# A change to a kernel

A Trainium2 kernel in raw Bass for eight cores. Each change is traced through the code before it is run; then its result is given, and at the end why.

## The inputs

From the reference program:

~~~python
kernel_name = 'mk_sandwich_d1_jaxref_1024_9a4362'
~~~

The reference program's inputs, by name, type and shape, before any split over the cores:

~~~text
L0_attn_x: float32 [8, 4096, 1024]
L0_attn_W_qkv: float32 [1024, 3072]
L0_attn_W_o: float32 [1024, 1024]
L0_ffn_w1: float32 [4096, 1024]
L0_ffn_b1: float32 [4096]
L0_ffn_w2: float32 [1024, 4096]
L0_ffn_b2: float32 [1024]
L0_ffn_gamma: float32 [1024]
L0_ffn_beta: float32 [1024]
~~~

## The kernel

This version passes the check below. Parts that the changes do not touch are left out, as marked.

~~~python
import numpy as np
import contextlib
import concourse.bass as bass
import concourse.mybir as mybir
from concourse.bass_utils import run_bass_kernel_spmd
F32 = mybir.dt.float32
BF16 = mybir.dt.bfloat16
FP8 = mybir.dt.float8e4
I32 = mybir.dt.int32
AF = mybir.ActivationFunctionType
ALU = mybir.AluOpType
AX = mybir.AxisListType
M32 = 12582912.0
EPS = 1e-5
D = 1024
HID = 4096
NWP = 32
def build(NT=4096):
    T = NT // 128
    assert T == 32
    nc = bass.Bass("TRN2", target_bir_lowering=False)
    x_h = nc.dram_tensor("x", [NT, D], F32, kind="ExternalInput").ap()
    wqkv_h = nc.dram_tensor("w_qkv", [D, 3 * D], F32, kind="ExternalInput").ap()
    wo_h = nc.dram_tensor("w_o", [D, D], F32, kind="ExternalInput").ap()
    w1_h = nc.dram_tensor("w1", [HID, D], F32, kind="ExternalInput").ap()
    b1_h = nc.dram_tensor("b1", [1, HID], F32, kind="ExternalInput").ap()
    w2_h = nc.dram_tensor("w2", [D, HID], F32, kind="ExternalInput").ap()
    b2_h = nc.dram_tensor("b2", [1, D], F32, kind="ExternalInput").ap()
    gamma_h = nc.dram_tensor("gamma", [1, D], F32, kind="ExternalInput").ap()
    beta_h = nc.dram_tensor("beta", [1, D], F32, kind="ExternalInput").ap()
    out_h = nc.dram_tensor("out", [NT, D], F32, kind="ExternalOutput").ap()
    x1_h = nc.dram_tensor("x1s", [NT, D], F32, kind="Internal").ap()
    es = contextlib.ExitStack()
    SB_BYTES = 212768
    arena = es.enter_context(nc.sbuf_tensor("arena", [128, SB_BYTES // 4], F32))
    base = (nc.sbuf_base - SB_BYTES + 31) // 32 * 32
    def at(name, off, shape, dt):
        return nc.alloc_sbuf_tensor_at(name, [128] + shape, dt, offset=base + off).ap()
    O_WQKV = 0
    O_WO = O_WQKV + 49152
    O_W1 = O_WO + 16384
    O_W2 = O_W1 + 32768
    O_X = O_W2 + 32768
    O_H1T = O_X + 16384
    O_H1F = O_H1T + 4096
    O_KT = O_H1F + 4096
    O_KF = O_KT + 4096
    O_QF = O_KF + 4096
    O_QT = O_QF + 4096
    O_V = O_QT + 2048
    O_Y = O_V + 2048
    O_SBD = O_Y + 2048
    O_SC = O_SBD + 2048
    O_KSQ = O_SC + 4096
    O_JUNK = O_KSQ + 4096
    O_PC = O_JUNK + 1024
    O_LT = O_PC + 16384
    O_WQT = O_LT + 4096
    O_MASK = O_WQT + 2048
    O_ONES = O_MASK + 256
    O_B1R = O_ONES + 512
    O_ST = O_B1R + 2048
    assert O_ST + 2048 <= SB_BYTES
    wqkv = at("wqkv", O_WQKV, [8, 3072], BF16)
    wo = at("wo", O_WO, [8, 1024], BF16)
    w1p = at("w1p", O_W1, [4, HID], BF16)
    w1q = w1p.bitcast(FP8).rearrange("p b (n e) -> p b n e", e=2)
    w2p = at("w2p", O_W2, [16, D], BF16)
    w2q = w2p.bitcast(FP8).rearrange("p b (n e) -> p b n e", e=2)
    kst = at("kst", O_W1, [8, 1024], F32)
    wost = at("wost", O_W2, [8, 1024], F32)
    xs = at("xs", O_X, [4, 1024], F32)
    h1t = at("h1t", O_H1T, [2, 1024], BF16)
    h1f = at("h1f", O_H1F, [2, 8, 128], BF16)
    kt = at("kt", O_KT, [2, 1024], BF16)
    kf = at("kf", O_KF, [2, 8, 128], BF16)
    qf = at("qf", O_QF, [2, 8, 128], BF16)
    qt = at("qt", O_QT, [1024], BF16)
    vt = at("vt", O_V, [1024], BF16)
    yf = at("yf", O_Y, [8, 128], BF16)
    sbd = at("sbd", O_SBD, [8, 128], BF16)
    scT = at("scT", O_SC, [2, 8, 128], BF16)
    ksq = at("ksq", O_KSQ, [1024], F32)
    junk = at("junk", O_JUNK, [512], BF16)
    pc = at("pc", O_PC, [4, 1024], F32)
    lt = at("lt", O_LT, [2, 1024], BF16)
    wqtp = at("wqtp", O_WQT, [2, 512], BF16)
    wqt = wqtp.bitcast(FP8).rearrange("p i (n e) -> p i n e", e=2)
    mask = at("mask", O_MASK, [128], BF16)
    ones = at("ones", O_ONES, [128], F32)
    b1r = at("b1r", O_B1R, [1024], BF16)
    st = at("st", O_ST, [512], F32)
    iid = at("iid", O_KSQ, [128], I32)
# ... lines 94 to 100 left out
    zb = at("zb", O_WQKV + 40960, [2, 1024], F32)
    gam = at("gam", O_PC, [1024], F32)
    bet = at("bet", O_PC + 4096, [1024], F32)
    b2b = at("b2b", O_PC + 8192, [1024], F32)
    h4 = at("h4", O_PC + 12288, [1024], F32)
    xq1t = [at("xq1t0", O_LT, [1152], BF16), at("xq1t1", O_KSQ, [1152], BF16)]
    xq1f = [at("xq1f0", O_H1T, [9, 128], BF16), at("xq1f1", O_H1F, [9, 128], BF16)]
    _sc = [0]
    def cols(n):
        a = _sc[0]
        _sc[0] += n
        assert _sc[0] <= 512
        return st[:, a:a + n]
    epsv, eps2v = cols(1), cols(1)
    bn1, mv1, sd1, r1, nb1 = cols(12), cols(4), cols(2), cols(2), cols(2)
# ... lines 116 to 120 left out
    acc1, acc2, tot = cols(NWP), cols(NWP), cols(2)
    wm, wms, th, nth = cols(2), cols(2), cols(2), cols(2)
# ... lines 123 to 125 left out
    def c1(ap, i):
        return ap[:, i:i + 1]
    PP = [es.enter_context(nc.psum_tensor(f"pp{i}", [128, 1024], F32)) for i in range(3)]
    PZ = es.enter_context(nc.psum_tensor("pz", [128, 1024], F32))
    PM = PZ[:, 0:512]
    PSS = PZ[:, 512:1024]
    def nK(t):
        return 0 if t == 0 else 3 + 7 * (t - 1)
    def nQ(t):
        return 1 if t == 0 else 3 + 7 * (t - 1) + 3
    def nV(t):
        return 2 if t == 0 else 3 + 7 * (t - 1) + 5
    def nSC(t, g):
        return 3 + 7 * t + 1 + g
    def nY(t):
        return 3 + 7 * t + 4
    def nWO(t):
        return 3 + 7 * t + 6
    def nF(t, s):
        if t == 0:
            return 3 + 7 * (T - 1) + (0, 3, 5, 7)[s]
        return 3 + 7 * T + 1 + 4 * (t - 1) + s
    def pair(n):
        return PP[n % 3]
    def half(n, h):
        return PP[n % 3][:, h * 512:(h + 1) * 512]
    def sem(name):
        return es.enter_context(nc.semaphore(name))
    s_fr = [sem(f"pair_emptied{i}") for i in range(3)]
    def emptied(n, h=1):
        return 2 * (n // 3) + 1 + h
    def before(n, h=1):
        return 2 * (n // 3) - 1 + h
# ... lines 159 to 163 left out
    s_qld, s_vld = sem("wq_loaded"), sem("wv_loaded")
    s_kc, s_osum, s_oc = sem("wk_centred"), sem("wo_summed"), sem("wo_centred")
# ... lines 166 to 170 left out
    s_sd2, s_bn3, s_sd3 = sem("ln2_sd"), sem("ln3_stats"), sem("ln3_sd")
    s_ksq, s_ksr, s_ksd = sem("k_squares"), sem("k_sums"), sem("k_sd")
    s_h1tp = [sem(f"h1_transposed{i}") for i in range(2)]
    s_ktp = [sem(f"k_transposed{i}") for i in range(2)]
    s_qtp = [sem(f"q_transposed{i}") for i in range(2)]
    s_K, s_Q, s_V = sem("pe_k"), sem("pe_q"), sem("pe_v")
    s_sc, s_Y, s_upd, s_wo = sem("pe_scores"), sem("pe_y"), sem("pe_state"), sem("pe_wo")
    s_S = sem("state_out")
    s_wld = [sem(f"piece_loaded{i}") for i in range(4)]
    s_abs, s_lt, s_q = sem("piece_summed"), sem("piece_lt"), sem("piece_quantized")
    s_wtp = [sem(f"piece_transposed{i}") for i in range(2)]
    s_tot, s_mm, s_th = sem("w_total"), sem("pe_w_mean"), sem("w_threshold")
    s_gbl = [sem(f"affine_loaded{i}") for i in range(3)]
    s_xq1 = sem("xq1")
    s_xq1tp = [sem(f"xq1_transposed{i}") for i in range(2)]
    s_f1, s_f2 = sem("pe_ffn1"), sem("pe_ffn2")
    s_xq2 = sem("xq2")
    s_xq2tp = [sem(f"xq2_transposed{i}") for i in range(4)]
    s_z, s_bn5, s_sd5, s_r5, s_zn, s_out = (sem("z_out"), sem("ln5_stats"), sem("ln5_sd"),
                                            sem("ln5_r"), sem("zn"), sem("out_ready"))
    plan = [[] for _ in range(T)]
    todo = ([("sum", 0, j) for j in range(NWP)], [("sum", 1, j) for j in range(NWP)],
            [("quant", 0, j) for j in range(NWP)] + [("quant", 1, j) for j in range(NWP)])
    for i in range(T):
        if i < 8:
            plan[i] = todo[0][4 * i:4 * i + 4]
        elif i < 16:
            plan[i] = todo[1][4 * (i - 8):4 * (i - 8) + 4] + todo[2][2 * (i - 9):2 * (i - 8)] * (i >= 9)
        else:
            plan[i] = todo[2][14 + 4 * (i - 16):18 + 4 * (i - 16)]
    pieces = [p for row in plan for p in row]
    assert len(pieces) == 4 * NWP
    place = {p: q for q, p in enumerate(pieces)}
    nsum = [sum(1 for p in pieces[:q] if p[0] == "sum") for q in range(len(pieces))]
    nqua = [sum(1 for p in pieces[:q] if p[0] == "quant") for q in range(len(pieces))]
    def piece_src(p):
        j = p[2]
        if p[1] == 0:
            return w1_h[j * 128:(j + 1) * 128, :]
        return (w2_h[(j // 4) * 128:(j // 4 + 1) * 128, :]
                .rearrange("p (e b n) -> p e b n", e=2, b=4)[:, :, j % 4, :])
    es.enter_context(nc.Block())
    def pe_program(PE):
        def proj(u, n, c0, sem_done):
            hf = h1f[:, u % 2]
            for h in range(2):
                if before(n, h) > 0:
                    PE.wait_ge(s_fr[n % 3], before(n, h))
                for kk in range(8):
                    if u == 0 and c0 == 1024 and h == 0:
                        PE.wait_ge(s_kc, kk + 1)
                    mi = PE.matmul(half(n, h), lhsT=hf[:, kk, :],
                                   rhs=wqkv[:, kk, c0 + h * 512:c0 + (h + 1) * 512],
                                   start=(kk == 0), stop=(kk == 7))
                mi.then_inc(sem_done, 1)
        def scores(t, g):
            n = nSC(t, g)
            PE.wait_ge(s_fr[n % 3], before(n))
            for h in range(8 * g, 8 * g + 8):
                par, j = h % 2, h // 2
                a = par * 512 + (j - 4 * g) * 128
                mi = PE.matmul(pair(n)[:, a:a + 128],
                               lhsT=kf[par * 64:par * 64 + 64, t % 2, j, :],
                               rhs=qf[par * 64:par * 64 + 64, t % 2, j, :],
                               start=True, stop=True, tile_position=(par * 64, 0),
                               skip_group_check=True)
            mi.then_inc(s_sc, 1)
        def attend(t):
            n = nY(t)
            PE.wait_ge(s_fr[n % 3], before(n))
            if t == 0:
                PE.wait_ge(s_S0, 1)
            else:
                PE.wait_ge(s_S, 2 * t)
            for j in range(8):
                PE.matmul(pair(n)[:, j * 128:(j + 1) * 128], lhsT=sbd[:, j, :],
                          rhs=qf[:, t % 2, j, :], start=(j % 4 == 0), stop=False,
                          skip_group_check=True)
            PE.wait_ge(s_fr[nV(t) % 3], emptied(nV(t)))
            for g in range(2):
                PE.wait_ge(s_fr[nSC(t, g) % 3], emptied(nSC(t, g)))
                for h in range(8 * g, 8 * g + 8):
                    par, j = h % 2, h // 2
                    mi = PE.matmul(pair(n)[par * 64:par * 64 + 64, j * 128:(j + 1) * 128],
                                   lhsT=vt[:, h * 64:(h + 1) * 64], rhs=scT[:, par, j, :],
                                   start=False, stop=True, tile_position=(0, par * 64),
                                   skip_group_check=True)
                mi.then_inc(s_Y, 1)
        def state(t):
            for h in range(16):
                par, j = h % 2, h // 2
                mi = PE.matmul(PSS[par * 64:par * 64 + 64, j * 64:(j + 1) * 64],
                               lhsT=kt[:, t % 2, h * 64:(h + 1) * 64],
                               rhs=vt[:, h * 64:(h + 1) * 64],
                               start=(t == 0 and h < 2), stop=True,
                               tile_position=(0, par * 64), skip_group_check=True)
            mi.then_inc(s_upd, 1)
        def out_proj(t):
            n = nWO(t)
            PE.wait_ge(s_fr[nY(t) % 3], emptied(nY(t)))
            for h in range(2):
                PE.wait_ge(s_fr[n % 3], before(n, h))
                for kk in range(8):
                    if t == 0 and h == 0:
                        PE.wait_ge(s_oc, kk + 1)
                    mi = PE.matmul(half(n, h), lhsT=yf[:, kk, :],
                                   rhs=wo[:, kk, h * 512:(h + 1) * 512],
                                   start=(kk == 0), stop=(kk == 7))
                mi.then_inc(s_wo, 1)
        def ffn1(t, slabs):
            xf = xq1f[t % 2]
            if 0 in slabs:
                PE.wait_ge(s_xq1tp[t % 2], 16 * (t // 2 + 1))
            for s in slabs:
                n = nF(t, s)
                PE.wait_ge(s_fr[n % 3], before(n))
                for h in range(2):
                    b = 2 * s + h
                    g = b % 4
                    PE.matmul(half(n, h), lhsT=xf[32 * g:32 * g + 4, 8, :],
                              rhs=b1r[32 * g:32 * g + 4, (b // 4) * 512:(b // 4) * 512 + 512],
                              start=True, stop=False, tile_position=(32 * g, 0),
                              skip_group_check=True)
            for s in slabs:
                n = nF(t, s)
                for h in range(2):
                    c0 = (2 * s + h) * 512
                    for kk in range(8):
                        mi = PE.matmul(half(n, h), lhsT=xf[:, kk, :],
                                       rhs=w1q[:, kk % 4, c0:c0 + 512, kk // 4],
                                       start=False, stop=(kk == 7), skip_group_check=True)
                mi.then_inc(s_f1, 1)
        def ffn2(t):
            for h in range(2):
                if t >= 1:
                    PE.wait_ge(s_z, 2 * (t - 1) + h + 1)
                for kk in range(32):
                    if h == 0 and kk % 8 == 0:
                        PE.wait_ge(s_xq2tp[kk // 8], 16 * (t + 1))
                    mi = PE.matmul(PZ[:, h * 512:(h + 1) * 512], lhsT=xq2f[:, t % 2, kk, :],
                                   rhs=w2q[:, kk % 16, h * 512:(h + 1) * 512, kk // 16],
                                   start=(kk == 0), stop=(kk == 31))
                mi.then_inc(s_f2, 1)
        PE.wait_ge(s_cst, 1)
        for i in range(-1, T):
            t, u = i, i + 1
            if u < T:
                PE.wait_ge(s_h1tp[u % 2], 16 * (u // 2 + 1))
                proj(u, nK(u), 1024, s_K)
            else:
                PE.wait_ge(s_wtp[0], 16 * NWP)
                PE.wait_ge(s_wtp[1], 16 * NWP)
                PE.wait_ge(s_b1r, 16 * 16)
                ffn1(0, [0])
            if t >= 0:
                PE.wait_ge(s_ktp[t % 2], 16 * (t // 2 + 1))
                PE.wait_ge(s_qtp[t % 2], 16 * (t // 2 + 1))
                scores(t, 0)
                scores(t, 1)
            if u < T:
                if u == 0:
                    PE.wait_ge(s_qld, 16)
                proj(u, nQ(u), 0, s_Q)
            else:
                ffn1(0, [1])
            if t >= 0:
                attend(t)
                if t < T - 1:
                    state(t)
            if u < T:
                if u == 0:
                    PE.wait_ge(s_vld, 16)
                proj(u, nV(u), 2048, s_V)
            else:
                ffn1(0, [2])
            if i in (8, 16):
                k = i // 8 - 1
                PE.wait_ge(s_tot, k + 1)
                PE.matmul(PM[:, k:k + 1], lhsT=ones[:], rhs=c1(tot, k), start=True,
                          stop=True, skip_group_check=True).then_inc(s_mm, 1)
            if t >= 0:
                out_proj(t)
        ffn1(0, [3])
        for t in range(T):
            if t + 1 < T:
                ffn1(t + 1, [0, 1])
                ffn1(t + 1, [2, 3])
            ffn2(t)
    def dve_program(V):
        def ln1(t):
            xb = xs[:, t % 4]
            V.wait_ge(s_xld[t % 4], 16 * (t // 4 + 1))
            V.bn_stats(out=bn1[:, 0:6], in_=xb[:, 0:512])
            V.bn_stats(out=bn1[:, 6:12], in_=xb[:, 512:1024])
            V.drain()
            V.bn_aggr(out=mv1[:, 2 * (t % 2):2 * (t % 2) + 2], in_=bn1[:]).then_inc(s_bn1, 1)
        def ln1_r(t):
            p = t % 2
            V.wait_ge(s_sd1, t + 1)
            V.reciprocal(out=c1(r1, p), in_=c1(sd1, p))
            V.drain()
            V.tensor_scalar(out=c1(nb1, p), in0=c1(mv1, 2 * p), scalar1=c1(r1, p),
                            scalar2=-1.0, op0=ALU.mult, op1=ALU.mult).then_inc(s_r1, 1)
        def x1(t):
            n = nWO(t)
            xb = xs[:, t % 4]
            V.wait_ge(s_sd2, t + 1)
            V.reciprocal(out=r2, in_=c1(sd2, t % 2))
            V.drain()
            for h in range(2):
                V.scalar_tensor_tensor(out=xb[:, h * 512:(h + 1) * 512], in0=half(n, h),
                                       scalar=r2, in1=xb[:, h * 512:(h + 1) * 512],
                                       op0=ALU.mult, op1=ALU.add).then_inc(s_fr[n % 3], 1)
        def ln3(t):
            xb = xs[:, t % 4]
            V.drain()
            V.bn_stats(out=bn3[:, 0:6], in_=xb[:, 0:512])
            V.bn_stats(out=bn3[:, 6:12], in_=xb[:, 512:1024])
            V.drain()
            V.bn_aggr(out=mv3[:, 2 * t:2 * t + 2], in_=bn3[:]).then_inc(s_bn3, 1)
        def masks(t):
            if t >= 1:
                V.wait_ge(s_Y, 2 * t)
            for g in range(2):
                n = nSC(t, g)
                V.wait_ge(s_sc, 2 * t + g + 1)
                V.tensor_tensor(
                    out=scT[:, :, 4 * g:4 * g + 4, :],
                    in0=pair(n).rearrange("p (a j n) -> p a j n", a=2, j=4),
                    in1=mask[:].unsqueeze(1).unsqueeze(1).broadcast_to([128, 2, 4, 128]),
                    op=ALU.mult).then_inc(s_fr[n % 3], 2)
        def k_sums(t):
            V.wait_ge(s_ksq, t + 1)
            V.tensor_reduce(out=khs, in_=ksq[:].rearrange("p (h e) -> p h e", e=64),
                            axis=AX.X, op=ALU.add).then_inc(s_ksr, 1)
        def v_scaled(t):
            n = nV(t)
            V.wait_ge(s_ksd, t + 1)
            V.reciprocal(out=rk, in_=ksd)
            V.drain()
            V.wait_ge(s_V, 2 * t + 2)
            V.tensor_tensor(out=vt[:].rearrange("p (h e) -> p h e", e=64),
                            in0=pair(n).rearrange("p (h e) -> p h e", e=64),
                            in1=rk.unsqueeze(-1).broadcast_to([128, 16, 64]),
                            op=ALU.mult).then_inc(s_fr[n % 3], 2)
        def quant_piece(p):
            q = place[p]
            j = nqua[q]
            V.wait_ge(s_lt, j + 1)
            if j >= 2:
                V.wait_ge(s_wtp[j % 2], 16 * (j // 2))
            V.scalar_tensor_tensor(out=wqt[:, j % 2].rearrange("p n e -> p e n"),
                                   in0=pc[:, q % 4].rearrange("p (e n) -> p e n", e=2),
                                   scalar=c1(th, p[1]),
                                   in1=lt[:, j % 2].rearrange("p (e n) -> p e n", e=2),
                                   op0=ALU.is_gt, op1=ALU.subtract,
                                   saturate=False).then_inc(s_q, 1)
        def w_total(k):
            V.wait_ge(s_abs, NWP * (k + 1))
            V.tensor_reduce(out=c1(tot, k), in_=(acc1, acc2)[k], axis=AX.X,
                            op=ALU.add).then_inc(s_tot, 1)
        def w_threshold(k):
            V.wait_ge(s_mm, k + 1)
            V.tensor_scalar(out=c1(wm, k), in0=PM[:, k:k + 1], scalar1=1.0 / (D * HID),
                            scalar2=EPS, op0=ALU.mult, op1=ALU.max)
            V.drain()
            V.tensor_scalar(out=c1(wms, k), in0=c1(wm, k), scalar1=1.0 / 127.0,
                            scalar2=None, op0=ALU.mult)
            V.tensor_scalar(out=c1(th, k), in0=c1(wm, k), scalar1=0.5, scalar2=None,
                            op0=ALU.mult)
            V.tensor_scalar(out=c1(nth, k), in0=c1(wm, k), scalar1=-0.5, scalar2=None,
                            op0=ALU.mult)
            V.drain().then_inc(s_th, 1)
        def front_a(t):
            V.wait_ge(s_xld[t % 4], 16 * ((T + t) // 4 + 1))
            if t == 0:
                V.wait_ge(s_gbl[0], 16)
                V.wait_ge(s_gbl[1], 16)
            if t < 2:
                V.memset(xq1t[t][:, 1024:1152], 0.0)
            V.scalar_tensor_tensor(out=h4[:], in0=xs[:, t % 4], scalar=c1(mv3, 2 * t),
                                   in1=gam[:], op0=ALU.subtract, op1=ALU.mult)
            V.drain()
            V.scalar_tensor_tensor(out=h4[:], in0=h4[:], scalar=c1(c3, t), in1=bet[:],
                                   op0=ALU.mult, op1=ALU.add)
# ... lines 456 to 482 left out
        def absmax(t, s):
            n = nF(t, s)
            V.wait_ge(s_fr[n % 3], emptied(n))
            V.tensor_reduce(out=c1(amq, s), in_=gsb[:, s * 1024:(s + 1) * 1024], axis=AX.X,
                            op=ALU.max, apply_absolute_value=True)
# ... lines 488 to 523 left out
        def ln5_r(t):
            p = t % 2
            V.wait_ge(s_sd5, t + 1)
            V.reciprocal(out=c1(r5, p), in_=c1(sd5, p))
            V.drain()
            V.tensor_scalar(out=c1(nb5, p), in0=c1(mv5, 2 * p), scalar1=c1(r5, p),
                            scalar2=-1.0, op0=ALU.mult, op1=ALU.mult).then_inc(s_r5, 1)
        def final(t):
            V.wait_ge(s_zn, t + 1)
            V.tensor_tensor(out=xs[:, t % 4], in0=zb[:, t % 2], in1=xs[:, t % 4],
                            op=ALU.add).then_inc(s_out, 1)
# ... lines 535 to 540 left out
        V.tensor_scalar(out=mask[:], in0=iid[:], scalar1=0, scalar2=None, op0=ALU.is_ge)
# ... lines 542 to 556 left out
        V.tensor_copy(out=b1hi[:], in_=b1w[:])
        V.drain()
        V.tensor_tensor(out=b1lo[:], in0=b1w[:], in1=b1hi[:], op=ALU.subtract)
        V.drain().then_inc(s_b1s, 1)
        for i in range(-1, T + 1):
# ... lines 562 to 564 left out
            if 0 <= t - 1 < T:
                x1(t - 1)
            if f < T:
                ln1_r(f)
            if 0 <= t - 1 < T:
                ln3(t - 1)
            if t == 8 or t == 16:
                w_total(t // 8 - 1)
            if t == 9 or t == 17:
                w_threshold(t // 8 - 1)
            if 0 <= t < T:
                if t == 0:
                    V.wait_ge(s_b1r, 16 * 16)
                    V.memset(sbd[:], 0.0).then_inc(s_S0, 1)
                masks(t)
            if u < T:
                k_sums(u)
            if 0 <= t - 1 < T:
                V.wait_ge(s_sd3, t)
                V.reciprocal(out=c1(c3, t - 1), in_=c1(sd3, (t - 1) % 2))
            now = [p for p in plan[t] if p[0] == "quant"] if 0 <= t < T else []
            for p in now[:2]:
                quant_piece(p)
            if u < T:
                v_scaled(u)
            for p in now[2:]:
                quant_piece(p)
            if T - 2 <= t < T:
                front_a(f - T)
# ... lines 594 to 617 left out
    def act_program(A):
        def ln1_sd(t):
            p = t % 2
            A.wait_ge(s_bn1, t + 1)
            A.activation(out=c1(sd1, p), in_=c1(mv1, 2 * p + 1), func=AF.Sqrt,
                         bias=epsv).then_inc(s_sd1, 1)
        def h1(t):
            A.wait_ge(s_r1, t + 1)
            if t >= 2:
                A.wait_ge(s_h1tp[t % 2], 16 * (t // 2))
            A.activation(out=h1t[:, t % 2], in_=xs[:, t % 4], func=AF.Identity,
                         scale=c1(r1, t % 2), bias=c1(nb1, t % 2)).then_inc(s_h1, 1)
        def ln2_sd(t):
            n = nWO(t)
            A.wait_ge(s_wo, 2 * t + 1)
            A.activation(out=junk[:], in_=half(n, 0), func=AF.Square, accum_out=c1(ssq, 0))
            A.drain()
            A.activation(out=b0, in_=c1(ssq, 0), func=AF.Identity, scale=1.0 / D, bias=epsv)
            A.wait_ge(s_wo, 2 * t + 2)
            A.activation(out=junk[:], in_=half(n, 1), func=AF.Square, accum_out=c1(ssq, 1))
            A.drain()
            A.activation(out=c1(sd2, t % 2), in_=c1(ssq, 1), func=AF.Sqrt, scale=1.0 / D,
                         bias=b0).then_inc(s_sd2, 1)
        def ln3_sd(t):
            A.wait_ge(s_bn3, t + 1)
            A.activation(out=c1(sd3, t % 2), in_=c1(mv3, 2 * t + 1), func=AF.Sqrt,
                         scale=1.0 + EPS, bias=eps2v).then_inc(s_sd3, 1)
        def k_out(t):
            n = nK(t)
            if t >= 2:
                A.wait_ge(s_upd, t - 1)
                A.wait_ge(s_ktp[t % 2], 16 * (t // 2))
            for h in range(2):
                A.wait_ge(s_K, 2 * t + h + 1)
                A.copy(out=kt[:, t % 2, h * 512:(h + 1) * 512],
                       in_=half(n, h)).then_inc(s_fr[n % 3], 1)
            A.drain()
            if t >= 1:
                A.wait_ge(s_ksr, t)
            A.activation(out=ksq[:], in_=kt[:, t % 2], func=AF.Square).then_inc(s_ksq, 1)
        def q_out(t):
            n = nQ(t)
            if t >= 1:
                A.wait_ge(s_qtp[(t - 1) % 2], 16 * ((t - 1) // 2 + 1))
            for h in range(2):
                A.wait_ge(s_Q, 2 * t + h + 1)
                A.copy(out=qt[:, h * 512:(h + 1) * 512],
                       in_=half(n, h)).then_inc(s_fr[n % 3], 1)
        def k_sd(t):
            A.wait_ge(s_ksr, t + 1)
            A.activation(out=ksd, in_=khs, func=AF.Sqrt, scale=1.0 / 64,
                         bias=epsv).then_inc(s_ksd, 1)
        def y_out(t):
            n = nY(t)
            for h in range(2):
                A.wait_ge(s_Y, 2 * t + h + 1)
                A.copy(out=yf[:, 4 * h:4 * h + 4, :],
                       in_=half(n, h).rearrange("p (j n) -> p j n", n=128)
                       ).then_inc(s_fr[n % 3], 1)
        def state_out(t):
            A.wait_ge(s_upd, t + 1)
            for par in range(2):
                pp = slice(par * 64, par * 64 + 64)
                A.copy(out=sbd[pp, :, par * 64:par * 64 + 64],
                       in_=PSS[pp, :].rearrange("p (j e) -> p j e", e=64)).then_inc(s_S, 1)
        def piece_sum(p):
            q = place[p]
            A.wait_ge(s_wld[q % 4], 16 * (q // 4 + 1))
            A.activation(out=pc[:, q % 4], in_=pc[:, q % 4], func=AF.Abs,
                         accum_out=c1((acc1, acc2)[p[1]], p[2])).then_inc(s_abs, 1)
        def gelu(t, s):
            n = nF(t, s)
            A.wait_ge(s_f1, 4 * t + s + 1)
            if t >= 1:
                A.wait_ge(s_xq2, 4 * (t - 1) + s + 1)
            A.activation(out=gsb[:, s * 1024:(s + 1) * 1024], in_=pair(n)[:], func=AF.Gelu,
                         scale=c1(dq1, t % 2)).then_inc(s_fr[n % 3], 2)
        def ln5_sd(t):
            p = t % 2
            A.wait_ge(s_bn5, t + 1)
            A.activation(out=c1(sd5, p), in_=c1(mv5, 2 * p + 1), func=AF.Sqrt,
                         bias=epsv).then_inc(s_sd5, 1)
        def zn(t):
            p = t % 2
            A.wait_ge(s_r5, t + 1)
            A.activation(out=zb[:, p], in_=zb[:, p], func=AF.Identity, scale=c1(r5, p),
                         bias=c1(nb5, p)).then_inc(s_zn, 1)
# ... lines 705 to 707 left out
        for i in range(-1, T):
            t, u, f = i, i + 1, i + 2
            if t >= 1:
                ln2_sd(t - 1)
            if f < T:
                ln1_sd(f)
            if u < T:
                k_out(u)
            if f < T:
                h1(f)
            if t >= 1:
                ln3_sd(t - 1)
            if u == T:
                gelu(0, 0)
            now = [p for p in plan[t] if p[0] == "sum"] if t >= 0 else []
            if t == 0:
                A.wait_ge(s_b1r, 16 * 16)
                for kk in range(8):
                    A.wait_ge(s_old[kk], 16)
                    A.activation(out=wojk[:], in_=wost[:, kk], func=AF.Identity,
                                 scale=-1.0 / D, accum_out=c1(nmo, kk)).then_inc(s_osum, 1)
                    A.drain()
            for p in now[:1]:
                piece_sum(p)
            if u < T:
                q_out(u)
                k_sd(u)
            else:
                gelu(0, 1)
            if t >= 0:
                y_out(t)
            if 0 <= t < T - 1:
                state_out(t)
            for p in now[1:]:
                piece_sum(p)
            if u == T:
                gelu(0, 2)
        ln2_sd(T - 1)
        ln3_sd(T - 1)
        gelu(0, 3)
        for t in range(T + 1):
            if t >= 1:
# ... lines 750 to 757 left out
    def sp_program(SP):
        def rows(ap, t):
            return ap[t * 128:(t + 1) * 128, :]
        for t in range(2):
            SP.dma_start(out=xs[:, t], in_=rows(x_h, t)).then_inc(s_xld[t], 16)
        for kk in range(8):
            SP.dma_start(out=kst[:, kk],
                         in_=wqkv_h[kk * 128:(kk + 1) * 128, 1024:2048]).then_inc(s_kld[kk], 16)
        SP.wait_ge(s_cst, 1)
        for g in range(4):
            SP.dma_start(out=b1w[32 * g:32 * g + 1].rearrange("p (c n) -> p c n", c=2),
                         in_=b1_h.rearrange("o (c g n) -> o c g n", c=2, g=4)[:, :, g, :]
                         ).then_inc(s_b1, 16)
        SP.wait_ge(s_h1, 1)
        SP.dma_start_transpose(out=h1f[:, 0], in_=h1t[:, 0]).then_inc(s_h1tp[0], 16)
        SP.dma_start(out=xs[:, 2], in_=rows(x_h, 2)).then_inc(s_xld[2], 16)
        SP.wait_ge(s_h1, 2)
        SP.dma_start_transpose(out=h1f[:, 1], in_=h1t[:, 1]).then_inc(s_h1tp[1], 16)
        SP.wait_ge(s_b1s, 1)
        for g in range(4):
            for r in range(4):
                SP.dma_start(out=b1r[32 * g + r:32 * g + r + 1],
                             in_=(b1hi, b1hi, b1lo, b1lo)[r][32 * g:32 * g + 1]
                             ).then_inc(s_b1r, 16)
        for i in range(-1, T):
            t, u, f = i, i + 1, i + 2
            if t >= 1:
                n = nWO(t - 1)
                SP.wait_ge(s_fr[n % 3], emptied(n))
                SP.dma_start(out=rows(x1_h, t - 1), in_=xs[:, (t - 1) % 4]
                             ).then_inc(s_xst[(t - 1) % 4], 16)
            if u < T:
                SP.wait_ge(s_fr[nK(u) % 3], emptied(nK(u)))
                if u >= 2:
                    SP.wait_ge(s_sc, 2 * (u - 1))
                SP.dma_start_transpose(out=kf[:, u % 2], in_=kt[:, u % 2]
                                       ).then_inc(s_ktp[u % 2], 16)
            if 2 <= f < T:
                SP.wait_ge(s_h1, f + 1)
                SP.wait_ge(s_V, 2 * (f - 1))
                SP.dma_start_transpose(out=h1f[:, f % 2], in_=h1t[:, f % 2]
                                       ).then_inc(s_h1tp[f % 2], 16)
            if t >= 0:
                x = t + 3
                if t >= 1:
                    SP.wait_ge(s_xst[x % 4], 16 * ((t - 1) // 4 + 1))
                    SP.wait_ge(s_bn3, t)
                SP.dma_start(out=xs[:, x % 4], in_=rows(x_h, x) if x < T else rows(x1_h, x - T)
                             ).then_inc(s_xld[x % 4], 16)
            if u < T:
                SP.wait_ge(s_fr[nQ(u) % 3], emptied(nQ(u)))
                if u >= 2:
                    SP.wait_ge(s_Y, 2 * (u - 1))
                SP.dma_start_transpose(out=qf[:, u % 2], in_=qt[:]).then_inc(s_qtp[u % 2], 16)
            for p in plan[t] if t >= 0 else []:
                if p[0] == "quant":
                    j = nqua[place[p]]
                    SP.wait_ge(s_q, j + 1)
                    if p[1] == 0:
                        SP.dma_start_transpose(out=w1p[:, :, p[2] * 128:(p[2] + 1) * 128],
                                               in_=wqtp[:, j % 2]).then_inc(s_wtp[j % 2], 16)
                    else:
                        c, b = p[2] // 4, p[2] % 4
                        SP.dma_start_transpose(out=w2p[:, 4 * b:4 * b + 4, c * 128:(c + 1) * 128],
                                               in_=wqtp[:, j % 2]).then_inc(s_wtp[j % 2], 16)
            if t >= T - 2:
                SP.wait_ge(s_xq1, t - (T - 2) + 1)
                SP.dma_start_transpose(out=xq1f[t % 2], in_=xq1t[t % 2]
                                       ).then_inc(s_xq1tp[t % 2], 16)
        n = nWO(T - 1)
        SP.wait_ge(s_fr[n % 3], emptied(n))
        SP.dma_start(out=rows(x1_h, T - 1), in_=xs[:, (T - 1) % 4]
                     ).then_inc(s_xst[(T - 1) % 4], 16)
        SP.wait_ge(s_xst[(T - 1) % 4], 16 * ((T - 1) // 4 + 1))
        SP.wait_ge(s_bn3, T)
        SP.dma_start(out=xs[:, 3], in_=rows(x1_h, 3)).then_inc(s_xld[3], 16)
        for s in range(4):
            SP.wait_ge(s_xq2, s + 1)
# ... lines 836 to 864 left out
    def pool_program(GP):
        GP.iota(out=iid[:], pattern=[[1, 128]], base=0, channel_multiplier=-1)
        GP.drain().then_inc(s_iota, 1)
        wsrc = wqkv_h.rearrange("(c p) n -> p c n", p=128)
        GP.dma_start(out=wqkv[:, :, 0:1024], in_=wsrc[:, :, 0:1024]).then_inc(s_qld, 16)
        GP.dma_start(out=wqkv[:, :, 2048:3072], in_=wsrc[:, :, 2048:3072]).then_inc(s_vld, 16)
        GP.wait_ge(s_qld, 16)
        for kk in range(8):
            GP.dma_start(out=wost[:, kk], in_=wo_h[kk * 128:(kk + 1) * 128, :]
                         ).then_inc(s_old[kk], 16)
        for kk in range(8):
            GP.wait_ge(s_osum, kk + 1)
            GP.tensor_scalar(out=wo[:, kk], in0=wost[:, kk], scalar1=c1(nmo, kk),
                             scalar2=None, op0=ALU.add).then_inc(s_oc, 1)
        def below(p):
            q = place[p]
            j = nqua[q]
            GP.wait_ge(s_th, p[1] + 1)
            GP.wait_ge(s_wld[q % 4], 16 * (q // 4 + 1))
            if j >= 2:
                GP.wait_ge(s_q, j - 1)
            GP.tensor_scalar(out=lt[:, j % 2], in0=pc[:, q % 4], scalar1=c1(nth, p[1]),
                             scalar2=None, op0=ALU.is_lt).then_inc(s_lt, 1)
        for q, p in enumerate(pieces):
            if q >= 4:
                o = pieces[q - 4]
                if o[0] == "sum":
                    GP.wait_ge(s_abs, nsum[q - 4] + 1)
                else:
                    GP.wait_ge(s_q, nqua[q - 4] + 1)
            dst = pc[:, q % 4]
            if p[1] == 1:
                dst = dst.rearrange("p (e n) -> p e n", e=2)
            GP.dma_start(out=dst, in_=piece_src(p)).then_inc(s_wld[q % 4], 16)
            if q >= 2 and pieces[q - 2][0] == "quant":
                below(pieces[q - 2])
        below(pieces[-2])
        below(pieces[-1])
        GP.wait_ge(s_q, 2 * NWP)
        for k, (dst, src) in enumerate(((gam, gamma_h), (bet, beta_h), (b2b, b2_h))):
            GP.dma_start(out=dst[:], in_=src.partition_broadcast(128)).then_inc(s_gbl[k], 16)
    pe_program(nc.tensor)
    dve_program(nc.vector)
    act_program(nc.scalar)
    sp_program(nc.sync)
    pool_program(nc.gpsimd)
    es.close()
    return nc
def kernel(L0_attn_x, L0_attn_W_qkv, L0_attn_W_o, L0_ffn_w1, L0_ffn_b1,
           L0_ffn_w2, L0_ffn_b2, L0_ffn_gamma, L0_ffn_beta):
# ... lines 915 to 931 left out
~~~

## The check

Each version is built for the chip and then run in the instruction-level simulator with its race detector on. The run must end, and the outputs must be finite and agree with the reference within bounds. A version can fail by a data race, a semaphore race, a deadlock, NaN or inf, wrong values, a read of memory that it has not written, or a refusal by the build. The simulator fills memory that was never written with NaN and refuses most reads of bytes that still belong to an earlier tile.

## Change 1, to the kernel above

~~~diff
--- before.py
+++ after.py
@@ -42,7 +42,7 @@
     O_W2 = O_W1 + 32768
     O_X = O_W2 + 32768
     O_H1T = O_X + 16384
-    O_H1F = O_H1T + 4096
+    O_H1F = O_H1T + 2048
     O_KT = O_H1F + 4096
     O_KF = O_KT + 4096
     O_QF = O_KF + 4096
@@ -56,7 +56,7 @@
     O_PC = O_JUNK + 1024
     O_LT = O_PC + 16384
     O_WQT = O_LT + 4096
-    O_MASK = O_WQT + 2048
+    O_MASK = O_WQT + 4096
     O_ONES = O_MASK + 256
     O_B1R = O_ONES + 512
     O_ST = O_B1R + 2048
@@ -70,7 +70,7 @@
     kst = at("kst", O_W1, [8, 1024], F32)
     wost = at("wost", O_W2, [8, 1024], F32)
     xs = at("xs", O_X, [4, 1024], F32)
-    h1t = at("h1t", O_H1T, [2, 1024], BF16)
+    h1t = at("h1t", O_H1T, [1024], BF16)
     h1f = at("h1f", O_H1F, [2, 8, 128], BF16)
     kt = at("kt", O_KT, [2, 1024], BF16)
     kf = at("kf", O_KF, [2, 8, 128], BF16)
@@ -84,7 +84,7 @@
     junk = at("junk", O_JUNK, [512], BF16)
     pc = at("pc", O_PC, [4, 1024], F32)
     lt = at("lt", O_LT, [2, 1024], BF16)
-    wqtp = at("wqtp", O_WQT, [2, 512], BF16)
+    wqtp = at("wqtp", O_WQT, [4, 512], BF16)
     wqt = wqtp.bitcast(FP8).rearrange("p i (n e) -> p i n e", e=2)
     mask = at("mask", O_MASK, [128], BF16)
     ones = at("ones", O_ONES, [128], F32)
@@ -104,7 +104,7 @@
     b2b = at("b2b", O_PC + 8192, [1024], F32)
     h4 = at("h4", O_PC + 12288, [1024], F32)
     xq1t = [at("xq1t0", O_LT, [1152], BF16), at("xq1t1", O_KSQ, [1152], BF16)]
-    xq1f = [at("xq1f0", O_H1T, [9, 128], BF16), at("xq1f1", O_H1F, [9, 128], BF16)]
+    xq1f = [at("xq1f0", O_WQT, [9, 128], BF16), at("xq1f1", O_H1F, [9, 128], BF16)]
     _sc = [0]
     def cols(n):
         a = _sc[0]
@@ -132,18 +132,18 @@
     def nK(t):
         return 0 if t == 0 else 3 + 7 * (t - 1)
     def nQ(t):
-        return 1 if t == 0 else 3 + 7 * (t - 1) + 3
+        return 1 if t == 0 else 3 + 7 * (t - 1) + 1
     def nV(t):
-        return 2 if t == 0 else 3 + 7 * (t - 1) + 5
+        return 2 if t == 0 else 3 + 7 * (t - 1) + 4
     def nSC(t, g):
-        return 3 + 7 * t + 1 + g
+        return 3 + 7 * t + 2 + g
     def nY(t):
-        return 3 + 7 * t + 4
+        return 3 + 7 * t + 5
     def nWO(t):
         return 3 + 7 * t + 6
     def nF(t, s):
         if t == 0:
-            return 3 + 7 * (T - 1) + (0, 3, 5, 7)[s]
+            return 3 + 7 * (T - 1) + (0, 1, 4, 7)[s]
         return 3 + 7 * T + 1 + 4 * (t - 1) + s
     def pair(n):
         return PP[n % 3]
@@ -178,7 +178,7 @@
     s_S = sem("state_out")
     s_wld = [sem(f"piece_loaded{i}") for i in range(4)]
     s_abs, s_lt, s_q = sem("piece_summed"), sem("piece_lt"), sem("piece_quantized")
-    s_wtp = [sem(f"piece_transposed{i}") for i in range(2)]
+    s_wtp = [sem(f"piece_transposed{i}") for i in range(4)]
     s_tot, s_mm, s_th = sem("w_total"), sem("pe_w_mean"), sem("w_threshold")
     s_gbl = [sem(f"affine_loaded{i}") for i in range(3)]
     s_xq1 = sem("xq1")
@@ -188,16 +188,21 @@
     s_xq2tp = [sem(f"xq2_transposed{i}") for i in range(4)]
     s_z, s_bn5, s_sd5, s_r5, s_zn, s_out = (sem("z_out"), sem("ln5_stats"), sem("ln5_sd"),
                                             sem("ln5_r"), sem("zn"), sem("out_ready"))
+    gap = 12
+    line = [("sum", 0, j) for j in range(NWP)] + [("sum", 1, j) for j in range(gap)]
+    for j in range(NWP - gap):
+        line += [("sum", 1, gap + j), ("quant", 0, j)]
+    line += [("quant", 0, j) for j in range(NWP - gap, NWP)]
+    line += [("quant", 1, j) for j in range(NWP)]
+    cost = {"sum": 1.0, "quant": 1.75}
+    share = sum(cost[p[0]] for p in line) / (T - 2)
     plan = [[] for _ in range(T)]
-    todo = ([("sum", 0, j) for j in range(NWP)], [("sum", 1, j) for j in range(NWP)],
-            [("quant", 0, j) for j in range(NWP)] + [("quant", 1, j) for j in range(NWP)])
-    for i in range(T):
-        if i < 8:
-            plan[i] = todo[0][4 * i:4 * i + 4]
-        elif i < 16:
-            plan[i] = todo[1][4 * (i - 8):4 * (i - 8) + 4] + todo[2][2 * (i - 9):2 * (i - 8)] * (i >= 9)
-        else:
-            plan[i] = todo[2][14 + 4 * (i - 16):18 + 4 * (i - 16)]
+    spent = 0.0
+    for p in line:
+        plan[min(int(spent / share), T - 3)].append(p)
+        spent += cost[p[0]]
+    last_sum = [max(i for i in range(T) if ("sum", k, NWP - 1) in plan[i]) for k in range(2)]
+    assert all(p[0] == "sum" or last_sum[p[1]] + 2 <= i for i in range(T) for p in plan[i])
     pieces = [p for row in plan for p in row]
     assert len(pieces) == 4 * NWP
     place = {p: q for q, p in enumerate(pieces)}
@@ -211,9 +216,9 @@
                 .rearrange("p (e b n) -> p e b n", e=2, b=4)[:, :, j % 4, :])
     es.enter_context(nc.Block())
     def pe_program(PE):
-        def proj(u, n, c0, sem_done):
+        def proj(u, n, c0, sem_done, halves=(0, 1)):
             hf = h1f[:, u % 2]
-            for h in range(2):
+            for h in halves:
                 if before(n, h) > 0:
                     PE.wait_ge(s_fr[n % 3], before(n, h))
                 for kk in range(8):
@@ -318,15 +323,10 @@
                 PE.wait_ge(s_h1tp[u % 2], 16 * (u // 2 + 1))
                 proj(u, nK(u), 1024, s_K)
             else:
-                PE.wait_ge(s_wtp[0], 16 * NWP)
-                PE.wait_ge(s_wtp[1], 16 * NWP)
+                for k in range(4):
+                    PE.wait_ge(s_wtp[k], 16 * 2 * NWP // 4)
                 PE.wait_ge(s_b1r, 16 * 16)
                 ffn1(0, [0])
-            if t >= 0:
-                PE.wait_ge(s_ktp[t % 2], 16 * (t // 2 + 1))
-                PE.wait_ge(s_qtp[t % 2], 16 * (t // 2 + 1))
-                scores(t, 0)
-                scores(t, 1)
             if u < T:
                 if u == 0:
                     PE.wait_ge(s_qld, 16)
@@ -334,20 +334,27 @@
             else:
                 ffn1(0, [1])
             if t >= 0:
+                PE.wait_ge(s_ktp[t % 2], 16 * (t // 2 + 1))
+                PE.wait_ge(s_qtp[t % 2], 16 * (t // 2 + 1))
+                scores(t, 0)
+                scores(t, 1)
+            if u < T:
+                if u == 0:
+                    PE.wait_ge(s_vld, 16)
+                proj(u, nV(u), 2048, s_V, (0,))
+            else:
+                ffn1(0, [2])
+            if t >= 0:
                 attend(t)
                 if t < T - 1:
                     state(t)
             if u < T:
-                if u == 0:
-                    PE.wait_ge(s_vld, 16)
-                proj(u, nV(u), 2048, s_V)
-            else:
-                ffn1(0, [2])
-            if i in (8, 16):
-                k = i // 8 - 1
-                PE.wait_ge(s_tot, k + 1)
-                PE.matmul(PM[:, k:k + 1], lhsT=ones[:], rhs=c1(tot, k), start=True,
-                          stop=True, skip_group_check=True).then_inc(s_mm, 1)
+                proj(u, nV(u), 2048, s_V, (1,))
+            for k in range(2):
+                if t == last_sum[k] + 1:
+                    PE.wait_ge(s_tot, k + 1)
+                    PE.matmul(PM[:, k:k + 1], lhsT=ones[:], rhs=c1(tot, k), start=True,
+                              stop=True, skip_group_check=True).then_inc(s_mm, 1)
             if t >= 0:
                 out_proj(t)
         ffn1(0, [3])
@@ -417,9 +424,9 @@
             q = place[p]
             j = nqua[q]
             V.wait_ge(s_lt, j + 1)
-            if j >= 2:
-                V.wait_ge(s_wtp[j % 2], 16 * (j // 2))
-            V.scalar_tensor_tensor(out=wqt[:, j % 2].rearrange("p n e -> p e n"),
+            if j >= 4:
+                V.wait_ge(s_wtp[j % 4], 16 * (j // 4))
+            V.scalar_tensor_tensor(out=wqt[:, j % 4].rearrange("p n e -> p e n"),
                                    in0=pc[:, q % 4].rearrange("p (e n) -> p e n", e=2),
                                    scalar=c1(th, p[1]),
                                    in1=lt[:, j % 2].rearrange("p (e n) -> p e n", e=2),
@@ -568,10 +575,14 @@
                 ln1_r(f)
             if 0 <= t - 1 < T:
                 ln3(t - 1)
-            if t == 8 or t == 16:
-                w_total(t // 8 - 1)
-            if t == 9 or t == 17:
-                w_threshold(t // 8 - 1)
+            for k in range(2):
+                if t == last_sum[k] + 1:
+                    w_total(k)
+                if t == last_sum[k] + 2:
+                    w_threshold(k)
+            now = [p for p in plan[t] if p[0] == "quant"] if 0 <= t < T else []
+            for p in now[:1]:
+                quant_piece(p)
             if 0 <= t < T:
                 if t == 0:
                     V.wait_ge(s_b1r, 16 * 16)
@@ -582,8 +593,7 @@
             if 0 <= t - 1 < T:
                 V.wait_ge(s_sd3, t)
                 V.reciprocal(out=c1(c3, t - 1), in_=c1(sd3, (t - 1) % 2))
-            now = [p for p in plan[t] if p[0] == "quant"] if 0 <= t < T else []
-            for p in now[:2]:
+            for p in now[1:2]:
                 quant_piece(p)
             if u < T:
                 v_scaled(u)
@@ -623,9 +633,9 @@
                          bias=epsv).then_inc(s_sd1, 1)
         def h1(t):
             A.wait_ge(s_r1, t + 1)
-            if t >= 2:
-                A.wait_ge(s_h1tp[t % 2], 16 * (t // 2))
-            A.activation(out=h1t[:, t % 2], in_=xs[:, t % 4], func=AF.Identity,
+            if t >= 1:
+                A.wait_ge(s_h1tp[(t - 1) % 2], 16 * ((t - 1) // 2 + 1))
+            A.activation(out=h1t[:], in_=xs[:, t % 4], func=AF.Identity,
                          scale=c1(r1, t % 2), bias=c1(nb1, t % 2)).then_inc(s_h1, 1)
         def ln2_sd(t):
             n = nWO(t)
@@ -651,7 +661,9 @@
                 A.wait_ge(s_K, 2 * t + h + 1)
                 A.copy(out=kt[:, t % 2, h * 512:(h + 1) * 512],
                        in_=half(n, h)).then_inc(s_fr[n % 3], 1)
-            A.drain()
+        def k_square(t):
+            n = nK(t)
+            A.wait_ge(s_fr[n % 3], emptied(n))
             if t >= 1:
                 A.wait_ge(s_ksr, t)
             A.activation(out=ksq[:], in_=kt[:, t % 2], func=AF.Square).then_inc(s_ksq, 1)
@@ -713,13 +725,14 @@
                 ln1_sd(f)
             if u < T:
                 k_out(u)
+            else:
+                gelu(0, 0)
             if f < T:
                 h1(f)
+            if u < T:
+                k_square(u)
             if t >= 1:
                 ln3_sd(t - 1)
-            if u == T:
-                gelu(0, 0)
-            now = [p for p in plan[t] if p[0] == "sum"] if t >= 0 else []
             if t == 0:
                 A.wait_ge(s_b1r, 16 * 16)
                 for kk in range(8):
@@ -727,15 +740,17 @@
                     A.activation(out=wojk[:], in_=wost[:, kk], func=AF.Identity,
                                  scale=-1.0 / D, accum_out=c1(nmo, kk)).then_inc(s_osum, 1)
                     A.drain()
+            if u < T:
+                q_out(u)
+            else:
+                gelu(0, 1)
+            now = [p for p in plan[t] if p[0] == "sum"] if t >= 0 else []
             for p in now[:1]:
                 piece_sum(p)
-            if u < T:
-                q_out(u)
-                k_sd(u)
-            else:
-                gelu(0, 1)
             if t >= 0:
                 y_out(t)
+            if u < T:
+                k_sd(u)
             if 0 <= t < T - 1:
                 state_out(t)
             for p in now[1:]:
@@ -769,10 +784,10 @@
                          in_=b1_h.rearrange("o (c g n) -> o c g n", c=2, g=4)[:, :, g, :]
                          ).then_inc(s_b1, 16)
         SP.wait_ge(s_h1, 1)
-        SP.dma_start_transpose(out=h1f[:, 0], in_=h1t[:, 0]).then_inc(s_h1tp[0], 16)
+        SP.dma_start_transpose(out=h1f[:, 0], in_=h1t[:]).then_inc(s_h1tp[0], 16)
         SP.dma_start(out=xs[:, 2], in_=rows(x_h, 2)).then_inc(s_xld[2], 16)
         SP.wait_ge(s_h1, 2)
-        SP.dma_start_transpose(out=h1f[:, 1], in_=h1t[:, 1]).then_inc(s_h1tp[1], 16)
+        SP.dma_start_transpose(out=h1f[:, 1], in_=h1t[:]).then_inc(s_h1tp[1], 16)
         SP.wait_ge(s_b1s, 1)
         for g in range(4):
             for r in range(4):
@@ -795,7 +810,7 @@
             if 2 <= f < T:
                 SP.wait_ge(s_h1, f + 1)
                 SP.wait_ge(s_V, 2 * (f - 1))
-                SP.dma_start_transpose(out=h1f[:, f % 2], in_=h1t[:, f % 2]
+                SP.dma_start_transpose(out=h1f[:, f % 2], in_=h1t[:]
                                        ).then_inc(s_h1tp[f % 2], 16)
             if t >= 0:
                 x = t + 3
@@ -815,11 +830,11 @@
                     SP.wait_ge(s_q, j + 1)
                     if p[1] == 0:
                         SP.dma_start_transpose(out=w1p[:, :, p[2] * 128:(p[2] + 1) * 128],
-                                               in_=wqtp[:, j % 2]).then_inc(s_wtp[j % 2], 16)
+                                               in_=wqtp[:, j % 4]).then_inc(s_wtp[j % 4], 16)
                     else:
                         c, b = p[2] // 4, p[2] % 4
                         SP.dma_start_transpose(out=w2p[:, 4 * b:4 * b + 4, c * 128:(c + 1) * 128],
-                                               in_=wqtp[:, j % 2]).then_inc(s_wtp[j % 2], 16)
+                                               in_=wqtp[:, j % 4]).then_inc(s_wtp[j % 4], 16)
             if t >= T - 2:
                 SP.wait_ge(s_xq1, t - (T - 2) + 1)
                 SP.dma_start_transpose(out=xq1f[t % 2], in_=xq1t[t % 2]
~~~

### Trace

1. Hunks in order.
- O_H1F moves to O_H1T+2048, and O_MASK to O_WQT+4096. The offsets after O_WQT end up at net 0.
- h1t has one slot and wqtp has four. xq1f[0] moves to O_WQT.
- nQ, nV, nSC, nY and nF are renumbered over the three PSUM pairs.
- s_wtp has four semaphores.
- A cost-based `plan` replaces the old one, with `last_sum`.
- PE: `proj` takes halves. Q(u) comes before scores(t), V(u) half 0 before attend(t), and half 1 after state(t). The w-mean matmul sits at last_sum+1.
- DVE: `quant_piece` uses j % 4, the total and threshold follow last_sum, and `now[:1]` quant goes before masks.
- ACT: h1 waits for the previous transpose. k_square is split off, q_out goes before the first piece_sum, and k_sd after y_out.
- SP: transposes read h1t[:] and wqtp[:, j % 4].

2. Space. The shift is -2048 from O_H1F on and +2048 from O_MASK on, so O_ST is unchanged. h1t needs 2048 B and wqtp needs 4*1024 = 4096 B. Both fit.

3. PSUM ring. For iteration t, with u=t+1 and base b=3+7t, the order is K(u)=b, Q(u)=b+1, SC0=b+2, SC1=b+3, V(u)=b+4, Y=b+5, WO=b+6. The predecessors three back are V(t) for K(u), Y(t-1) for Q(u), WO(t-1) for SC0, K(u) for SC1, Q(u) for V(u), SC0 for Y and SC1 for WO. V(u) half 0 waits for 2*(n//3)-1, which q_out's first increment gives. Half 1 waits for the second. Can attend(t) sit between the halves? It needs SC0 and SC1 emptied by masks(t), and V(t) from the iteration before. Neither needs V(u) half 1. The ring itself has no cycle, provided DVE reaches masks(t).

4. h1t with one slot. ACT's h1(t) waits `s_h1tp[(t - 1) % 2]` at 16*((t-1)//2+1). For t=1 that is s_h1tp[0]>=16, and for t=2 s_h1tp[1]>=16. Each is the full count for the transpose that last read h1t. SP issued h1f(u) in its preceding iteration, so there is no cycle here.

5. The k_square split. `A.wait_ge(s_fr[n % 3], emptied(n))` covers ACT's own two copies into kt, and s_ksr>=t covers the earlier reader of ksq. k_sd(u) after y_out(t) needs k_sums(u), which DVE does after masks(t). v_scaled(u) then follows. This is consistent.

6. The plan by hand. `line` holds sums at indices 0..43 (32 of w1, then 12 of w2), 44 = ("sum",1,12), 45 = ("quant",0,0), 46 = sum, 47 = quant. The total cost is 64*1 + 64*1.75 = 176, so share = 176/30 = 5.867. Index 41: 41/5.867 = 6.99, row 6. Index 42: 7.16, row 7. Indices 43, 44, 45: 7.33, 7.50, 7.67, row 7. Index 46: spent 46.75, 7.97, row 7. Index 47: 47.75, 8.14, row 8. So plan[7] = [sum42, sum43, sum44, quant45, sum46]. The last w1 sum is index 31, 31/5.867 = 5.28, row 5. The assertion needs 5+2 <= 7, and it holds.

7. The threshold for quant45. DVE does w_total(0) at t=6, PE's matmul comes at t=6 before out_proj(6), and w_threshold(0) comes at t=7 ahead of the quant. s_tot, s_mm and s_th are all met.

8. Does quant45 get its `lt` before masks(7)? DVE at t=7 runs `for p in now[:1]: quant_piece(p)` and only then `masks(t)`. quant_piece has j = nqua[45] = 0 and waits `s_lt` >= 1. That increment comes from GpSimd's `below(pieces[45])`, which is called only at q=47, after the load of piece 47. Before that load comes the wait with o = pieces[43], a sum: `GP.wait_ge(s_abs, nsum[q - 4] + 1)`, and nsum[43]+1 = 44.

9. Who raises s_abs to 44? The 44th sum is index 43. ACT at i=7 has now = [42, 43, 44, 46]. `now[:1]` runs sum42 and raises s_abs to 43. Next is `y_out(7)`, which waits s_Y >= 15, then k_sd(8) and state_out(7), and only then `now[1:]` with sum43.
 s_Y >= 15 needs attend(7) on PE. attend(7) waits `before(nY(7))`: nY(7)=57, pair 0, count 38, which includes the emptying of nSC(7,0)=54. It also waits `emptied(nSC(7, g))`. Those increments come only from masks(7). DVE cannot reach masks(7), because it stands in quant_piece on s_lt.

10. The cycle is therefore DVE quant45 -> GpSimd below(45), behind the load of 47 -> ACT sum43 -> ACT y_out(7) -> PE attend(7) -> DVE masks(7) -> DVE quant45. Could a different schedule avoid it? Each queue runs its stream in program order, and s_abs has no source other than piece_sum. No timing frees it. In the code before the change, quants ran after masks and k_sums, so DVE would have fed attend first.

11. Check on the middle rows. In the alternating part, piece p-2 of a quant is itself a quant from earlier in DVE's order, so only the first quant meets a sum two places back. One occurrence is enough.

12. xq1f[0] is 2304 B at O_WQT, over wqtp slots 0, 1 and part of 2. Transposes j=60 (169/5.867 = 28.8, row 28), 61 and 62 (row 29) read those slots. The xq1f[0] write at t=30 waits on s_xq1. DVE's last s_wtp waits cover only j<=59, and PE's full waits of 256 come at i=31. The Trainium skill's DMA page says that the same queue does not order two DMAs' completion and that the completion semaphore is the order available. Whether another wait closes this possible race is not traced here, and front_b is partly left out. It lies at t=30, long after t=7.

13. Weighing. The wait cycle at t=7 holds on every schedule and comes first. The overlap at t=30 is never reached. The forecast is a deadlock, with DVE, GpSimd, ACT and PE all stopped in iteration 7.

Verdict before the run: it deadlocks (chance of passing: 3 in 100).

### Result

The version deadlocked.

~~~text
DeadlockException: Deadlock detected!
simulate(): machine quiescent with 5 timeline(s) still parked — deadlock:
  Core 0: ACT waits for PE, PE waits for ACT.
  Core 0: ACT is stuck at I-13253 (EventSemaphore, just before kernel.py:686): pe_y (Sem162) is 14 and must be >= 15. PE I-1215 (Matmult, kernel.py:259) would add 1, but comes 19 instructions after I-1196, where PE is stuck; 49 more instructions would add to it.
  Core 0: PE is stuck at I-1196 (EventSemaphore, just before kernel.py:251): pair_emptied0 (Sem100) is 36 and must be >= 38. ACT I-13254 (TensorCopy, kernel.py:686) would add 1, but comes 1 instruction after I-13253, where ACT is stuck; 132 more instructions would add to it.
  Core 0: DVE is stuck at I-9576 (EventSemaphore, just before kernel.py:429): piece_lt (Sem171) is 0 and must be >= 1. PL I-16030 (TensorScalarPtr, kernel.py:901) would add 1, but comes 4 instructions after I-16026, where PL is stuck; 63 more instructions would add to it.
  Core 0: PL is stuck at I-16026 (EventSemaphore, just before kernel.py:913): piece_summed (Sem170) is 43 and must be >= 44. ACT I-13263 (Activation, kernel.py:698) would add 1, but comes 10 instructions after I-13253, where ACT is stuck; 20 more instructions would add to it.
  Core 0: SP is stuck at I-14852 (EventSemaphore, just before kernel.py:832): piece_quantized (Sem172) is 0 and must be >= 1. DVE I-9577 (TensorScalarPtr, kernel.py:429) would add 1, but comes 1 instruction after I-9576, where DVE is stuck; 63 more instructions would add to it.
~~~

## Trying a fix

Steps 8 to 10 found this cycle: piece_lt 0 of 1, piece_summed 43 of 44, pe_y 14 of 15, pair_emptied0 36 of 38. The first quant must need only the sum before y_out; `gap = 11` supplies that. For step 12's overlap the patch also has SP wait for the full s_wtp counts.

~~~diff
--- before.py
+++ after.py
@@ -189,5 +189,5 @@
     s_z, s_bn5, s_sd5, s_r5, s_zn, s_out = (sem("z_out"), sem("ln5_stats"), sem("ln5_sd"),
                                             sem("ln5_r"), sem("zn"), sem("out_ready"))
-    gap = 12
+    gap = 11
     line = [("sum", 0, j) for j in range(NWP)] + [("sum", 1, j) for j in range(gap)]
     for j in range(NWP - gap):
@@ -837,4 +837,6 @@
                                                in_=wqtp[:, j % 4]).then_inc(s_wtp[j % 4], 16)
             if t >= T - 2:
+                for k in range(4):
+                    SP.wait_ge(s_wtp[k], 16 * 2 * NWP // 4)
                 SP.wait_ge(s_xq1, t - (T - 2) + 1)
                 SP.dma_start_transpose(out=xq1f[t % 2], in_=xq1t[t % 2]
~~~

The first quant becomes piece 44, still in row 7; its `below` needs sum 42, which ACT runs before y_out(7). Later mixed rows have their first quant in place one or two, so they need only earlier rows. All 64 piece transposes are issued by row 29, so each new wait for 256 is met before xq1f[0] is written. The left-out aliases remain the main risk. Chance of passing: 85 in 100.

The patched version passed the check.

The run confirms that the patched version has no wait cycle; it was not run on a chip. `gap = 11` cures that fault, giving up one w2 sum of lead. No run tested the SP waits alone. Step 12's overlap touches `wqtp` slots 0 to 2, so "full s_wtp counts" asks too much: the wait on `s_wtp[3]` is extra order. Moving `for p in now[:1]` behind `k_sums(u)` would also break the cycle, but undoes that hunk. Behind `masks(t)` alone is not enough: ACT's `k_sd(8)` waits for `k_sums(8)` and stands ahead of sum 43, which the first quant needs.

## Why change 1 failed

The deciding rule comes from the code and the message: each queue passes its waits in program order, and every remaining increment of the awaited semaphores lies behind a stuck wait. A chip would hang too. Before the change, `masks(t)` and `k_sums(u)` stood ahead of the row's first `quant_piece`, so that a sum placed after `y_out(t)` could still be reached while DVE waited.

The trace in hindsight. The forecast before the run was right. Steps 6 to 10 decided it, and their numbers recount correctly and match the message. Step 10's cycle leaves out SP, which is only a victim, stuck on `piece_quantized`. Step 11's "only the first quant" holds inside the alternating part alone: quant 84, just after it, also has a sum two places back, piece 82. It is not the first quant of its row 16, so it stands behind `masks(16)` and `k_sums(17)` and makes no such cycle.

Step 12's doubt, the `xq1f[0]` write over `wqtp` slots 0 to 2, was never reached in the failing run. The patched version waits on SP for all piece transposes before that write, so its pass does not show whether the check would have raised the overlap. That step rests partly on the left-out front_b. Steps 7 to 10 take `t = i` for DVE from left-out lines, and the message bears this out.

To carry over. When a consumer's work is moved ahead of another task on an in-order queue, follow the producer's lookahead loads and buffer-reuse waits for the first item. Check that none of them needs something the delayed task must release.
